# A change to a kernel

A Trainium2 kernel in raw Bass. Each change is traced through the code before it is run; then its result is given, and at the end why.

## The inputs

The reference program's inputs, by name, type and shape:

~~~text
L0_attn_x: float32 [8, 512, 128]
L0_attn_w_qkv: float32 [384, 128]
L0_attn_w_out: float32 [128, 128]
L0_attn_b_out: float32 [128]
L0_ffn_gate_w: float32 [8, 128]
L0_ffn_w1: float32 [8, 128, 352]
L0_ffn_w2: float32 [8, 352, 128]
L0_ffn_w3: float32 [8, 128, 352]
L0_ffn_sw1: float32 [128, 192]
L0_ffn_sw2: float32 [192, 128]
L0_ffn_sw3: float32 [128, 192]
L0_c: float32 [8, 128]
L0_wmod: float32 [128, 768]
L1_attn_wq_lat: float32 [128, 32]
L1_attn_wk_lat: float32 [128, 32]
L1_attn_wv_lat: float32 [128, 32]
L1_attn_wq_heads: float32 [32, 128]
L1_attn_wk_heads: float32 [32, 128]
L1_attn_wv_heads: float32 [32, 128]
L1_attn_w_proj: float32 [128, 128]
L1_attn_b_proj: float32 [128]
L1_ffn_Wr: float32 [128, 8]
L1_ffn_W1: float32 [8, 128, 128]
L1_ffn_W2: float32 [8, 128, 128]
L1_c: float32 [8, 128]
L1_wmod: float32 [128, 768]
~~~

## The kernel

This version passes the check below. Parts that the changes do not touch are left out, as marked.

~~~python
from contextlib import ExitStack
import numpy as np
import concourse.bass as bass
from concourse import mybir
F32 = mybir.dt.float32
BF16 = mybir.dt.bfloat16
U32 = mybir.dt.uint32
ALU = mybir.AluOpType
ACT = mybir.ActivationFunctionType
AX = mybir.AxisListType
NB, S, D = 8, 512, 128
NT = S // 128
N = 2 * NB
H, DH = 16, 8
E = 8
NG = H // 4
NSTK = 4
NES = 8
NST = 4
NMT = 2 * (2 * S) // 128 + E - 1
NXL = (NMT + 3) // 4
KA, KB = 6 * DH, 6 * DH + 3
PLACES = [[(0, 1, 3), (3, 2, 2), (4, 1, 1)], [(2, 1, 3), (1, 4, 2), (0, 1, 1)]]
# ... lines 24 to 27 left out
ONES = float(np.array([0x3F803F80], np.uint32).view(np.float32)[0])
W0 = {"q": 0, "k": 128, "v": 256, "o": 384, "g": 512}
W0N = 520
W1 = {"lat": 0, "q": 128, "k": 256, "v": 384, "o": 512, "g": 640}
# ... lines 32 to 34 left out
        self.eng, self.seen = eng, {}
    def wait_ge(self, sem, value):
        if self.seen.get(sem.name, 0) < value:
            self.eng.wait_ge(sem, value)
            self.seen[sem.name] = value
SHIFT = {"t": -0.12, "s": 1.02, "p": -0.35, "stack": -0.35, "pv": 0.11, "f": 0.37, "d": 1.41, "x": 1.14, "max": -0.38, "r": 0.26, "rr": 0.26, "u": -0.15, "g": -0.96, "bscore": -0.08, "expo": -0.08}
# ... lines 41 to 47 stand in the diff
        self.work = {}
    def add(self, engine, key, weight, urgency, after=(), lag=None, mode="full", opens=0, closes=()):
        lag = self.LAG[engine] if lag is None else lag
        family, i = key[0].split("_")[0], key[1] if len(key) > 1 else None
        urgency += SHIFT.get(family, 0.0)
        if i in range(NB, N):
            urgency += LATE.get(family, 0.0)
        if i in range(N - 3, N):
            urgency += LAST.get(family, 0.0)
        self.work[key] = (engine, weight, round(urgency, 3), after, lag, mode, opens, closes)
# ... lines 58 to 67 left out
        left, ready = {}, {}
# ... lines 69 to 78 left out
        held, mode, moved = {}, None, 0.0
        todo = {e: [] for e in self.LAG}
# ... lines 81 to 136 left out
def after_t(i):
    return ("t_rv" if T_ON_DVE[i] else "t_res", i)
# ... lines 139 to 141 left out
def plan():
    p = Plan()
    add = p.add
    def load(name, urgency, lag, cost=0.6, after=()):
        add("SP", ("ld", name), cost, urgency, after, lag=lag)
    load("x0", -10.0, 3.0)
    load("c0", -9.9, 3.0)
    load("w0", -9.8, 3.0)
# ... lines 150 to 157 stand in the diff
        load(name, 1.0 + 0.1 * n, 4.0, after=[("stack", 1, 1)])
    add("POOL", ("c_more", 0), 5.5, 0.0, [("p_lo", 0, 1)])
    add("POOL", ("c_more", 1), 5.0, 0.5, [("c_more", 0), ("p_lo", 1, 1)])
    for c in range(2):
        for h in range(2):
# ... lines 163 to 168 stand in the diff
        u = -9.0 + 10.2 * l
        add("ACT", ("m_ld", l), 0.95, -10.0 + 10.4 * l, [("score", 0, 0, 0, 0)] if l else [], lag=5.0)
# ... lines 171 to 173 left out
        add("DVE", ("m_out", l), 0.2, u, [("m_mm", l)], closes=[("m_mm", l)])
        add("DVE", ("m_one", l), 0.14, u, [("m_out", l)])
# ... lines 176 to 209 stand in the diff
                for t in range(NT):
                    n = S if big else 128 * (t + 1)
# ... lines 212 to 224 left out
        exps = []
        for g in range(NG):
            f = g // 2
            for j in range(NT):
                u = i + 1.0 + 0.25 * g + 0.0625 * j
                n = S if big else S - 128 * j
                m = NT * (NG * i + g) + j - NES // 2
# ... lines 232 to 238 stand in the diff
                add("PE", ("pv", i, g, j), 0.12 + 0.86 * n / 512, u + 0.06, exps[-2:] + [("p_vs", i)] + ([("pv", i, g, j - 1)] if j else []), mode="cols", opens=int(j == 0))
            add("ACT", ("u_copy", i, g), 0.49, u + 0.1, [("pv", i, g, 3), ("u_st", i - (g < 2), (g - 2) % NG)], closes=[("pv", i, g, 0)])
# ... lines 241 to 244 left out
        add("SP", ("t_st", i), 0.4, u, [("t_rc", i)], lag=1.2)
        add("SP", ("t_ld", i), 0.6, u, [("t_st", i), ("t_o", i - 1)], lag=2.8)
# ... lines 247 to 253 stand in the diff
        else:
            add("POOL", after_t(i), 2.6, u, [("t_add", i), ("t_gt", i)])
# ... lines 256 to 262 stand in the diff
        add("PE", ("f_gate", i), 0.88, u, [("f_ht", i)], opens=1)
        add("DVE", ("f_lg", i), 0.58, u, [("f_gate", i), ("f_idx", i - 1)], closes=[("f_gate", i)])
        add("ACT", ("f_exp", i), 0.14, u, [("f_lg", i)])
        add("DVE", ("f_top", i), 0.95, u, [("f_exp", i), ("r_keep", i - 1), ("d_comb", i - 1)])
        add("DVE", ("f_idx", i), 1.1, u, [("f_top", i), ("c_more", 1)])
        if big:
# ... lines 269 to 275 stand in the diff
                add("ACT", ("s_th", i, n), 0.49, u, [("s_up", i, n, 0), ("s_gate", i - 1, n), ("m_gm", 1)])
                add("DVE", ("s_gate", i, n), 0.6, u, [("s_th", i, n), ("s_dn", i - 1), ("m_gm", 0)], closes=[("s_up", i, n, 0)])
# ... lines 278 to 282 left out
        if big and i % 2:
            q = i // 2
            u = i + 2.45
# ... lines 286 to 298 stand in the diff
                    if j % 12 == 0:
                        add("SP", ("x_reg", q, h), 1.0, u - 0.35, [("rr_tex", q), ("x_w", q - (h == 0), NMT - 1 if h == 0 else 11)], lag=0.1)
                    L = j // 4
# ... lines 302 to 308 stand in the diff
                            [("x_turn", q, L), ("x_up", q, j - 5, 1) if L > 1 else ("x_up", q - 1, NMT - 4 if L == 0 else NMT - 1, 1),
# ... lines 310 to 323 left out
                    add("ACT", ("x_y", q, j), 0.16, u, [("x_dn", q, j), ("m_st", 0)]
# ... lines 325 to 330 stand in the diff
                add("SP", ("g_gc", i0), 0.6, u - 0.3, [("m_st", 0), ("g_x", i0 - 1)], lag=5.0)
# ... lines 332 to 340 stand in the diff
            add("DVE", ("d_comb", i), 0.43, u, [("f_idx", i), ("d_y", i - 2, E - 1) if i < N - 1 else ("x_dn", *last_in(1))])
            for e in range(E):
# ... lines 343 to 345 left out
                old = [("s_dn", NB - 1), ("s_gate", NB - 1, 0), ("s_gate", NB - 1, 1)]
# ... lines 347 to 369 left out
def program(nc, xin, cT, wm, w0, we, ws, w1, wr1, wr2, bo, out):
    ctx = ExitStack()
    with ctx:
        def sb(name, shape, dt=F32):
            return ctx.enter_context(nc.sbuf_tensor(name, shape, dt))
        def dram(name, shape, dt=F32):
            return nc.dram_tensor(name, shape, dt, kind="Internal").ap()
        X = sb("X", [128, NB * NT, D])
        w0s = sb("w0s", [128, W0N])
        w1s = sb("w1s", [128, W1N])
        fs = sb("fs", [128, 640])
        wst = [sb(f"wst{i}", [128, 3, 384]) for i in range(NST)]
# ... lines 382 to 390 left out
        half = sb("half", [128, NT])
        QS = [sb(f"QS{i}", [128, 4, S], BF16) for i in range(NSTK)]
        KS = [sb(f"KS{i}", [128, 4, S], BF16) for i in range(NSTK)]
        VS = [sb(f"VS{i}", [128, NT, H, 9]) for i in range(3)]
        ES = [sb(f"ES{i}", [128, 2, S]) for i in range(NES)]
        US = [sb(f"US{i}", [128, S]) for i in range(2)]
        OT = sb("OT", [128, S])
# ... lines 398 to 402 left out
        mv = sb("mv", [128, 2, NT, 2])
# ... lines 404 to 413 stand in the diff
        hs = [sb(f"hs{i}", [128, 4, D]) for i in range(2)]
# ... lines 415 to 432 left out
        before = sb("before", [128, 128], BF16)
# ... lines 434 to 447 left out
        psum = ctx.enter_context(nc.psum_tensor("ps", [128, 8, 512], F32))
# ... lines 449 to 453 left out
        d_q = [dram(f"d_q{i}", [6, H * DH, S], BF16) for i in range(N)]
        d_k = [dram(f"d_k{i}", [6, H * DH, S], BF16) for i in range(N)]
# ... lines 456 to 459 left out
        d_h = [dram(f"d_h{i}", [NMT * 128, D]) for i in range(2)]
# ... lines 461 to 466 stand in the diff
        todo, bank, emptied, _ = plan()
        DMAS = {"stack": (4, 4), "max_st": (2, 1), "max_ld": (4, 2), "u_st": (2, 1), "u_ld": (1, 2), "t_st": (1, 1),
                "t_ld": (1, 1), "t_gt": (2, 1), "x_ld": (2, 1), "x_w": (NST, 1), "x_st": (2, 1), "g_gc": (1, 1), "m_st": (2, 1), "m_ld": (2, 2)}
        nth, total = {}, {}
        for e in todo:
            for k in todo[e]:
# ... lines 473 to 484 stand in the diff
            for c in range(2):
                s["r_sc", n, c] = ctx.enter_context(nc.semaphore(f"r_sc{n}{c}"))
        for name in ("t_mul", "r_hm", "rstd_a"):
            s[name] = ctx.enter_context(nc.semaphore(name))
        rstd_a = {u: 2 * n + 1 for n, u in enumerate(u for u in todo["POOL"] if u[0] in ("p_rstd", "f_rstd"))}
        for n in range(8):
            s["g_ga", n] = ctx.enter_context(nc.semaphore(f"g_ga{n}"))
# ... lines 492 to 499 stand in the diff
            return s[k[0]], nth[k]
        def slot(*k):
            return s[k[0], (nth[k] - 1) % DMAS[k[0]][0]]
        def ps(*k):
            return psum[:, bank[k][0], :]
# ... lines 505 to 512 left out
        def _(eng):
            q = Queue(eng)
            def open_banks(u):
                q.wait_ge(*on("c_ps"))
                for k in emptied[u]:
                    q.wait_ge(*on(*k))
            for u in todo["PE"]:
                k = u[0]
                if k in ("p_turn", "f_turn"):
# ... lines 522 to 525 left out
                    for t in range(NT):
                        mm = eng.transpose(ps(*u)[:, 128 * t:128 * t + 128], xn[w][:, t, :], ident[:, :])
                    mm.then_inc(s[k], 1)
                elif k == "m_mm":
# ... lines 530 to 533 left out
                    for c in range(6):
                        mm = eng.matmul(ps(*u)[:, 8 * c:8 * c + 8], wms[l][c // 3][:, 128 * (c % 3):128 * (c % 3) + 128],
                                        cs[:, l, 0, :], start=True, stop=True)
                    mm.then_inc(s["m_mm"], 1)
                elif k == "m_gm":
# ... lines 539 to 542 left out
                    for n, c in enumerate((2, 3, 4, 5)):
# ... lines 544 to 570 stand in the diff
                    i, f, pr, t = u[1:]
                    n, m = S if i < NB else 128 * (t + 1), (2 * i + f) % NSTK
                    q.wait_ge(*on("stack", i, f))
                    open_banks(u)
                    for a in range(2):
                        r = 64 * a
                        mm = eng.matmul(psum[:, bank[u][a], 0:n], QS[m][r:r + KA, pr, 128 * t:128 * t + 128],
                                        KS[m][r:r + KA, pr, 0:n], start=True, stop=i < NB)
                    if i >= NB:
                        q.wait_ge(s["ld", "c_code"], 32)
                        for a in range(2):
                            r = 64 * a
                            mm = eng.matmul(psum[:, bank[u][a], n - 128:n], codeq[r:r + 64, :], codek[r:r + 64, :],
                                            start=False, stop=True)
                    mm.then_inc(s["score"], 1)
# ... lines 586 to 590 left out
                elif k == "bscore":
# ... lines 592 to 597 stand in the diff
                        mm = eng.matmul(psum[:, bank[u][a], 0:S - q0], KS[m][r:r + KB, pr, 128 * j:128 * j + 128],
                                        QS[m][r:r + KB, pr, q0:S], start=True, stop=i < NB)
                    if i >= NB:
                        for a in range(2):
                            r = 64 * a
                            mm = eng.matmul(psum[:, bank[u][a], 0:128], codek[r:r + 64, :], codeq[r:r + 64, :],
                                            start=False, stop=True)
                    mm.then_inc(s["bscore"], 1)
                elif k == "pv":
# ... lines 607 to 612 left out
                    for a in range(4):
                        q.wait_ge(*on("expo", i, g // 2, g % 2, j, a // 2))
                        mm = eng.matmul(psum[32 * a:32 * a + 9, b, q0:S], VS[i % 3][:, j, 4 * g + a, :],
# ... lines 616 to 692 left out
                elif k == "d_dn":
# ... lines 694 to 697 left out
                    for t in range(NT):
                        mm = eng.matmul(ps(*u)[:, 128 * t:128 * t + 128], hd[e % 2][:, 128 * t:128 * t + 128], r2[:, e, :],
# ... lines 700 to 702 left out
        def _(eng):
            q = Queue(eng)
            own = ctx.enter_context(nc.semaphore("own"))
            n_own = 0
            for u in todo["DVE"]:
                k = u[0]
# ... lines 709 to 717 stand in the diff
                    eng.scalar_tensor_tensor(out=cs[:, l, 1, :], in0=cs[:, l, 0, :], scalar=1.0, in1=cs[:, l, 2, :],
                                             op0=ALU.add, op1=ALU.mult).then_inc(own, 1)
                    n_own += 1
                    q.wait_ge(own, n_own)
                    eng.tensor_scalar(cs[:, l, 0, :], cs[:, l, 1, :], 0.5, None, ALU.mult).then_inc(s[k], 1)
# ... lines 723 to 735 left out
                elif k == "m_fin":
# ... lines 737 to 757 stand in the diff
                    b = i % NB
                    if w == 1:
                        q.wait_ge(*on(*after_t(i)))
                    elif i < NB:
                        q.wait_ge(*on("ld", f"x{b}"))
                    else:
                        q.wait_ge(s["g_x"], 2 * (i - NB + 1))
# ... lines 765 to 773 left out
                    ins.then_inc(s[k], 1)
# ... lines 775 to 783 stand in the diff
                    q.wait_ge(*on("score", i, f, pr, t))
# ... lines 785 to 816 left out
                    eng.tensor_tensor(yT[:, :, :], ps("t_mm", i).rearrange("p (t f) -> p t f", t=NT),
                                      bos[:, l:l + 1, :].broadcast_to([128, NT, 128]), ALU.add).then_inc(s[k], 1)
# ... lines 819 to 1041 left out
        def _(eng):
            q = Queue(eng)
            for u in todo["ACT"]:
# ... lines 1045 to 1053 left out
                elif k in ("p_norm", "f_norm"):
# ... lines 1055 to 1061 left out
                    if w == 1 and i == 0:
                        q.wait_ge(*on("m_st", 1))
# ... lines 1064 to 1067 left out
                elif k in ("p_ht", "f_ht"):
                    w, i = (0, u[1]) if k == "p_ht" else (1, u[1])
# ... lines 1070 to 1081 stand in the diff
                        q.wait_ge(*on("f_gate", i - 2))
                        if i - 2 < NB:
# ... lines 1084 to 1086 left out
                        else:
                            q.wait_ge(*on("d_up", i - 2, E - 1))
# ... lines 1089 to 1112 stand in the diff
                    if i >= 3:
                        q.wait_ge(*on("pv", i - 3, NG - 1, NT - 1))
                    q.wait_ge(*on("p_v", i))
                    eng.activation(VS[i % 3][:, :, :, 0:8], ps("p_v", i).rearrange("p (t h d) -> p t h d", t=NT, h=H),
                                   ACT.Copy).then_inc(s[k], 1)
# ... lines 1118 to 1138 left out
                    eng.activation(US[g % 2][:, :], ps("pv", i, g, 0), ACT.Copy).then_inc(s[k], 1)
# ... lines 1140 to 1199 left out
        def _(eng):
            q = Queue(eng)
            c_pool, c_more = s["c_pool"], s["c_more"]
            for u in todo["POOL"]:
# ... lines 1204 to 1238 left out
                elif k in ("p_rstd", "f_rstd"):
# ... lines 1240 to 1242 left out
                    if i:
                        q.wait_ge(*on(("p_norm", "f_norm")[w], i - 1))
# ... lines 1245 to 1247 left out
                    eng.tensor_tensor(rs[:, w, 1, :], rs[:, w, 0, :], half[:, :], ALU.pow).then_inc(s["rstd_a"], 1)
                    q.wait_ge(s["rstd_a"], rstd_a[u] + 1)
                    eng.tensor_tensor(rs[:, w, 2, :], rs[:, w, 2, :], rs[:, w, 1, :], ALU.mult).then_inc(s[k], 1)
# ... lines 1251 to 1257 stand in the diff
                    q.wait_ge(*on("t_gt", i))
                    eng.tensor_tensor(yT[:, :, :], yT[:, :, :], GTs[i][:, 0:1, :].broadcast_to([128, NT, 128]),
                                      ALU.mult).then_inc(s["t_mul"], 1)
# ... lines 1261 to 1263 left out
                elif k == "r_hx":
                    i = u[1]
                    g = GTs[i]
                    q.wait_ge(*on("f_norm", i))
                    q.wait_ge(*on("t_gt", i))
                    if i < 2:
                        q.wait_ge(*on("m_st", 0))
                    else:
                        p = i // 2 - 1
                        for c in range(2):
                            q.wait_ge(s["r_sc", p % 2, c], 128 * (p // 2 + 1))
                    eng.tensor_tensor(hx[i % 2][:, :, :], xn[1][:, :, :], g[:, 2:3, :].broadcast_to([128, NT, 128]),
                                      ALU.mult).then_inc(s["r_hm"], 1)
                    q.wait_ge(s["r_hm"], nth[u])
                    eng.tensor_tensor(hx[i % 2][:, :, :], hx[i % 2][:, :, :], g[:, 1:2, :].broadcast_to([128, NT, 128]),
                                      ALU.add).then_inc(s[k], 1)
                elif k == "r_sc":
                    p, t8, c = u[1:]
                    q.wait_ge(*on("rr_pos", p))
                    q.wait_ge(*on("r_hx", 2 * p + t8 // NT))
# ... lines 1284 to 1291 stand in the diff
                        bounds_check=NMT * 128 - 1).then_inc(s["r_sc", p % 2, c], 16)
                elif k == "s_x":
                    i, b = u[1], u[1] % NB
                    q.wait_ge(*on("s_y", i))
                    q.wait_ge(*on("t_gt", i))
                    eng.tensor_tensor(yS[:, :, :], yS[:, :, :], GTs[i][:, 3:4, :].broadcast_to([128, NT, 128]),
                                      ALU.mult).then_inc(s[k], 1)
# ... lines 1299 to 1301 left out
                elif k == "g_ga":
                    i, t, c = u[1:]
                    n, p, t8 = NT * i + t, i // 2, NT * (i % 2) + t
                    m = 2 * (n % 4) + c
                    for L in range(NXL - 2, NXL):
# ... lines 1307 to 1314 stand in the diff
                        bounds_check=NMT * 128 - 1).then_inc(s["g_ga", m], 16)
                elif k == "g_x":
                    i = u[1]
                    q.wait_ge(*on("g_w", i, NT - 1))
                    q.wait_ge(*on("g_gc", i))
                    eng.tensor_tensor(cv[:, :, :], cv[:, :, :], GC[:, :].unsqueeze(1).broadcast_to([128, NT, 128]),
                                      ALU.mult).then_inc(s[k], 1)
# ... lines 1322 to 1349 left out
        def _(eng):
# ... lines 1351 to 1356 left out
            for u in todo["SP"]:
                k = u[0]
                if k == "ld":
                    to, of = loads[u[1]]
# ... lines 1361 to 1365 left out
                elif k == "c_h":
# ... lines 1367 to 1369 left out
                    for a in range(12 * h, 12 + (NMT - 12) * h, 4):
                        n = min(4, NMT - a)
                        eng.dma_start(hv[:, a:a + n, :], hs[0][:, 0:n, :]).then_inc(s["ld", f"c_h{c}"], 16)
                elif k == "m_st":
# ... lines 1374 to 1398 stand in the diff
                elif k == "max_st":
# ... lines 1400 to 1441 left out
                elif k == "t_ld":
                    i = u[1]
                    q.wait_ge(*on("t_st", i))
                    if i:
                        q.wait_ge(*on("t_o", i - 1))
                    rv = d_r[i]
                    eng.dma_start(DR[:, :], bass.AP(tensor=rv.tensor, offset=rv.offset,
                                                    ap=[[S, H], [0, DH], [1, S]])).then_inc(slot(*u), 16)
                elif k == "x_ld":
                    p, L = u[1:]
                    n = min(4, NMT - 4 * L)
                    for c in range(2):
                        q.wait_ge(s["r_sc", p % 2, c], 128 * (p // 2 + 1))
                    if p or L > 1:
                        q.wait_ge(*on("x_turn", p - (L < 2), (L - 2) % NXL))
                    else:
                        q.wait_ge(s["ld", "c_h0"], 96)
                    eng.dma_start(hs[(NXL * p + L) % 2][:, 0:n, :], d_h[p % 2].rearrange("(a p) f -> p a f", p=128)[:, 4 * L:4 * L + n, :]).then_inc(slot(*u), 16)
# ... lines 1460 to 1464 left out
                elif k == "x_w":
# ... lines 1466 to 1471 stand in the diff
                elif k == "x_st":
                    p, L = u[1:]
                    n = min(4, NMT - 4 * L)
                    q.wait_ge(*on("x_y", p, 4 * L + n - 1))
                    eng.dma_start(d_y[p].rearrange("(a p) f -> p a f", p=128)[:, 4 * L:4 * L + n, :],
                                  ys[(NXL * p + L) % 2][:, 0:n, :]).then_inc(slot(*u), 16)
# ... lines 1478 to 1484 left out
def kernel(**inputs):
# ... lines 1486 to 1491 left out
    def cols(w, n):
        out = _np.zeros((128, n), w.dtype)
        out[:w.shape[0], :w.shape[1]] = w
        return out
    pairs = _np.arange(128).reshape(8, 2, 8).transpose(2, 1, 0).reshape(128)
# ... lines 1497 to 1503 stand in the diff
        h[32 * n:32 * n + 32] = x[f"L1_attn_w{name}_heads"]
        heads.append(h if name == "v" else h[:, pairs])
    w1 = _np.concatenate([lat] + heads + [x["L1_attn_w_proj"], x["L1_ffn_Wr"]], 1)
# ... lines 1507 to 1514 left out
    ws = _np.concatenate([x["L0_ffn_sw1"], x["L0_ffn_sw3"], rows[:128], rows[128:]], 1)
# ... lines 1516 to 1529 left out
    for name, a in args.items():
        a = _np.ascontiguousarray(a)
        arrays[name] = a
        aps.append(nc.dram_tensor(name, a.shape, _mybir.dt.from_np(a.dtype), kind="ExternalInput").ap())
# ... lines 1534 to 1537 left out
~~~

## The check

Each version is built for the chip and then run in the instruction-level simulator with its race detector on. The run must end, and the outputs must be finite and agree with the reference within bounds. A version can fail by a data race, a semaphore race, a deadlock, NaN or inf, wrong values, a read of memory that it has not written, or a refusal by the build. The simulator fills memory that was never written with NaN and refuses most reads of bytes that still belong to an earlier tile. The race detector takes semaphore waits and drains, with what follows from them, as order. Queue order serves between TensorE's matmuls and transposes, except in the row-tile case below; on another engine it does not order a compute instruction's write after an earlier compute instruction's read, whatever the distance. It also counts as data races, when nothing orders them, two engines on one PSUM bank and 32-partition quadrant, reads included; two matmuls from different row tiles of one tiling mode into one bank and quadrant; and two Pool instructions in which different Q7 cores both read or both write the same 16 partitions, the cores being counted from each operand's start partition. A wait on an engine's compute instruction covers its earlier compute instructions. Most reads of SBUF or PSUM bytes last written under another tensor's name are refused, padding included.

## Change 1, to the kernel above

~~~diff
--- before.py
+++ after.py
@@ -41,7 +41,7 @@
 LATE = {"d": -0.05, "f": -0.22, "score": 0.12, "rowmax": 0.12, "t": 0.43, "max": 0.24, "g": 0.05, "u": 0.82, "s": -0.66}
 LAST = {"max": -0.05, "r": -0.08, "rr": -0.08, "pv": 0.15, "u": 1.18, "d": 0.19, "score": -0.02, "rowmax": -0.02, "g": -0.13}
 class Plan:
-    MOVES = {"stack": 2.7, "p_store": 3.4, "u_st": 0.8, "u_ld": 1.0, "t_ld": 0.8, "t_gt": 0.8, "x_ld": 1.06, "x_st": 1.06,
+    MOVES = {"stack": 3.8, "p_store": 0.8, "u_st": 0.8, "u_ld": 1.0, "t_ld": 0.8, "t_gt": 0.8, "x_ld": 1.06, "x_st": 1.06,
              "x_w": 2.0, "c_h": 3.2, "ld": 1.0, "r_sc": 0.27, "g_ga": 0.27, "d_out": 1.0}
     LAG = {"PE": 0.48, "DVE": 0.31, "ACT": 0.33, "POOL": 0.25, "SP": 1.8}
     def __init__(self):
@@ -150,8 +150,9 @@
     load("x1", -9.6, 3.0)
     add("POOL", ("c_pool",), 2.6, -10.0)
     add("DVE", ("c_ps",), 3.4, -10.0)
+    add("DVE", ("c_one",), 1.2, -1.0, [("m_one", 0)])
     for m in range(NSTK):
-        add("DVE", ("c_ks", m), 2.3, -1.0 + 0.3 * m, [("p_sub", 0, 1) if m else ("p_stats", 0)])
+        add("SP", ("c_ks", m), 0.8, 0.1 + 0.1 * m, [("c_one",)], lag=2.5)
     for b in range(2, NB):
         load(f"x{b}", b - 1.0, 5.0, after=[("stack", b - 1, 1)])
     for n, name in enumerate(("bo", "c1", "fs")):
@@ -163,6 +164,8 @@
             add("SP", ("c_h", c, h), 1.8, 2.8 + c + 0.3 * h, [("c_more", 0), ("score", 2 + c, 1, 1 + 2 * h, 0)], lag=5.0)
     add("SP", ("c_code",), 1.2, 4.5, [("c_more", 1), ("score", 4, 0, 0, 0)], lag=5.0)
     load("w1", 5.0, 8.0, after=[("score", 5, 0, 0, 0)])
+    add("PE", ("w_mm",), 0.75, 6.5, [("ld", "w1")], opens=1)
+    add("ACT", ("w_cp",), 0.4, 6.5, [("w_mm",)], closes=[("w_mm",)])
     load("r1", 6.0, 8.0, after=[("score", 6, 0, 0, 0)])
     load("r2", 7.0, 8.0, after=[("score", 7, 0, 0, 0)])
     for l in range(2):
@@ -176,34 +179,32 @@
         u = 1.1 + 0.2 * l
         add("PE", ("m_gm", l), 2.5, u, [("m_mm", l), ("score", 0, 0, 0, 0)], opens=1)
         add("DVE", ("m_gc", l), 0.6, u, [("m_gm", l)], closes=[("m_gm", l)])
-        add("DVE", ("m_fin", l), 3.0, u + 0.1, [("m_gc", l)])
+        add("DVE", ("m_fin", l), 1.8, u + 0.1, [("m_gc", l)])
         add("SP", ("m_st", l), 0.6, u + 0.1, [("m_fin", l)])
     for i in range(N):
         l, b = i // NB, i % NB
         big = l == 0
         add("DVE", ("p_stats", i), 1.19, i - 0.2, [("ld", f"x{b}") if big else ("g_x", i - NB), ("p_norm", i - 1), ("stack", i - 2, 1)])
         add("POOL", ("p_rstd", i), 1.9, i - 0.2, [("p_stats", i), ("c_pool",)])
-        add("ACT", ("p_norm", i), 0.9, i - 0.1, [("p_rstd", i), ("p_turn", i - 1)])
-        add("PE", ("p_turn", i), 0.45, i, [("p_norm", i), ("c_pool",), ("m_one", l), ("p_v", i - 1), ("p_proj", i - 1, 1), ("p_lat", i - 1)], opens=1)
-        add("ACT", ("p_ht", i), 0.67, i, [("p_turn", i), ("m_one", l)] + ([("p_v", i - 1), ("p_proj", i - 1, 0), ("p_proj", i - 1, 1)] if i <= NB else [("p_lat", i - 1)]), closes=[("p_turn", i)])
+        add("ACT", ("p_norm", i), 1.5, i - 0.1, [("p_rstd", i), ("p_turn", i - 1)])
+        add("PE", ("p_turn", i), 0.45, i, [("p_norm", i), ("c_pool",), ("m_one", l), ("p_v", i - 1), ("p_proj", i - 1, 1)], opens=1)
+        add("ACT", ("p_ht", i), 0.67, i, [("p_turn", i), ("m_one", l), ("p_v", i - 1), ("p_proj", i - 1, 0), ("p_proj", i - 1, 1)], closes=[("p_turn", i)])
         x = ("p_ht", i)
-        if not big:
-            add("PE", ("p_lat", i), 0.95, i, [("p_ht", i), ("ld", "w1")], opens=1)
-            add("ACT", ("p_latc", i), 0.49, i, [("p_lat", i)] + ([("p_v", i - 1), ("p_proj", i - 1, 0), ("p_proj", i - 1, 1)] if i > NB else []), closes=[("p_lat", i)])
-            x = ("p_latc", i)
+        ready = [("ld", "w0") if big else ("w_cp",)]
         for n in range(2):
             u = i + 0.05 + 0.05 * n
-            add("PE", ("p_proj", i, n), 0.95, u, [x, ("ld", f"w{l}"), ("p_store", i - 1, n), ("p_sub", i - 1 + n, 1 - n)], opens=1)
-            add("ACT", ("p_hi", i, n), 0.49, u, [("p_proj", i, n), ("p_store", i - 1, n)])
-            add("DVE", ("p_sub", i, n), 0.6, u, [("p_hi", i, n), ("p_lo", i - 1 + n, 1 - n)], closes=[("p_proj", i, n)])
+            add("PE", ("p_proj", i, n), 0.95, u, [x] + ready, opens=1)
+            add("ACT", ("p_hi", i, n), 0.49, u, [("p_proj", i, n)] + [("p_store", i - 1, n, c) for c in range(3)])
+            add("DVE", ("p_sub", i, n), 0.6, u, [("p_hi", i, n), ("p_lo", i - 1, n)], closes=[("p_proj", i, n)])
             add("ACT", ("p_mid", i, n), 0.52, u, [("p_sub", i, n)])
             add("POOL", ("p_lo", i, n), 1.16, u, [("p_mid", i, n)])
-            add("SP", ("p_store", i, n), 1.9, u, [("p_lo", i, n)], lag=2.6)
-        add("PE", ("p_v", i), 0.95, i + 0.15, [x, ("ld", f"w{l}"), ("pv", i - 3, NG - 1, 3)], opens=1)
+            for c, of in enumerate(("p_hi", "p_mid", "p_lo")):
+                add("SP", ("p_store", i, n, c), 0.63, u, [(of, i, n)], lag=2.6)
+        add("PE", ("p_v", i), 0.95, i + 0.15, [x] + ready + [("pv", i - 3, NG - 1, 3)], opens=1)
         add("ACT", ("p_vs", i), 0.49, i + 0.15, [("p_v", i), ("c_more", 0), ("pv", i - 3, NG - 1, 3)], closes=[("p_v", i)])
         for f in range(2):
             add("SP", ("stack", i, f), 2.1, i + 0.2 + 0.1 * f,
-                [("p_store", i, 0), ("p_store", i, 1), ("c_ks", (2 * i + f) % NSTK), ("bscore", i - 2, f, 1, NT - 1, 1)], lag=3.4)
+                [("p_store", i, n, c) for n in range(2) for c in range(3)] + [("bscore", i - 2, f, 1, NT - 1, 1)], lag=3.4)
         for f in range(2):
             done = []
             for pr in range(4):
@@ -232,7 +233,7 @@
                 old = [("pv", m // (NT * NG), m // NT % NG, m % NT)]
                 for pp in range(2):
                     add("PE", ("bscore", i, f, g % 2, j, pp), 0.01 + 0.22 * n / 512 + 0.06 * (not big), u + 0.03 * pp,
-                        [("max_ld", i, f)] + exps[-2:-1] + old, mode="half", opens=2)
+                        [("max_ld", i, f)] + [("c_ks", m) for m in range(NSTK) if i == 0] + exps[-2:-1] + old, mode="half", opens=2)
                     add("ACT", ("expo", i, f, g % 2, j, pp), 0.06 + 2 * n * 0.00083, u + 0.03 * pp,
                         [("bscore", i, f, g % 2, j, pp)] + old, closes=[("bscore", i, f, g % 2, j, pp)])
                     exps.append(("expo", i, f, g % 2, j, pp))
@@ -247,7 +248,7 @@
         add("SP", ("t_gt", i), 0.5, u - 0.5, [("m_st", l)] + ([("s_x", i - 2), ("r_hx", i - 2), after_t(i - 2), ("d_x", i - 2)]
             if i < N - 1 else [("x_dn", *last_in(0))]), lag=4.0)
         add("DVE", ("t_o", i), 0.61, u, [("t_ld", i)])
-        add("PE", ("t_mm", i), 0.95, u, [("t_o", i), ("ld", f"w{l}"), ("ld", "bo"), after_t(i - 1)], opens=1)
+        add("PE", ("t_mm", i), 0.95, u, [("t_o", i), ("ld", "bo"), after_t(i - 1)], opens=1)
         add("DVE", ("t_add", i), 0.61, u, [("t_mm", i), ("ld", "bo"), after_t(i - 1)], closes=[("t_mm", i)])
         if T_ON_DVE[i]:
             add("DVE", after_t(i), 1.4, u, [("t_add", i), ("t_gt", i)])
@@ -256,7 +257,7 @@
         u = i + 2.15
         add("DVE", ("f_stats", i), 1.19, u, [after_t(i), ("f_norm", i - 1)])
         add("POOL", ("f_rstd", i), 1.9, u, [("f_stats", i)])
-        add("ACT", ("f_norm", i), 0.9, u, [("f_rstd", i), ("f_turn", i - 1), ("r_hx", i - 1)])
+        add("ACT", ("f_norm", i), 1.5, u, [("f_rstd", i), ("f_turn", i - 1), ("r_hx", i - 1)])
         old = [("s_up", i - 2, 1, 1), ("f_gate", i - 2), ("d_up", i - 2, E - 1)] if i < N - 1 else [("x_dn", *last_in(0))]
         add("PE", ("f_turn", i), 0.45, u, [("f_norm", i)] + old, opens=1)
         add("ACT", ("f_ht", i), 0.67, u, [("f_turn", i)] + old, closes=[("f_turn", i)])
@@ -269,7 +270,7 @@
             q = i // 2
             u = i + 2.4
             add("DVE", ("r_keep", i), 0.25, u, [("f_idx", i), ("rr_pos", (i - 1) // 2 if i % 2 == 0 else -1), ("g_w", 2 * q - 3, NT - 1)])
-            add("POOL", ("r_hx", i), 2.6, u, [("f_norm", i), ("t_gt", i), ("m_st", 0)] + [("r_sc", q - 1, 7, 1), ("r_sc", q - 1, 7, 0)])
+            add("POOL", ("r_hx", i), 2.6, u, [("f_norm", i), ("t_gt", i), ("m_st", 0)] + [("r_sc", q - 1, n, c) for n in (6, 7) for c in range(2)])
             for n in range(2):
                 u = i + 2.4 + 0.15 * n
                 add("PE", ("s_up", i, n, 0), 0.9, u, [("f_ht", i), ("ld", "fs"), ("s_dn", i - 1), ("s_gate", i - 1, n)], opens=1)
@@ -286,13 +287,13 @@
             add("DVE", ("rr_oh", q), 0.14, u, [("r_keep", i - 1), ("r_keep", i)])
             add("PE", ("rr_mm", q), 0.3, u, [("rr_oh", q), ("c_more", 1)], opens=1)
             add("DVE", ("rr_a", q), 0.91, u, [("rr_mm", q)], closes=[("rr_mm", q)])
-            add("DVE", ("rr_pos", q), 2.15, u, [("rr_a", q), ("g_ga", 2 * q - 3, NT - 1, 1)])
+            add("DVE", ("rr_pos", q), 3.4, u, [("rr_a", q), ("g_ga", 2 * q - 3, NT - 1, 1)])
             add("DVE", ("rr_tex", q), 0.95, u, [("rr_pos", q), ("x_reg", q - 2, 1)])
-            last = two = ("rr_pos", q)
+            sent = [("rr_pos", q)] * 4
             for t in range(8):
                 for c in range(2):
-                    add("POOL", ("r_sc", q, t, c), 1.28, u, [two, ("rr_pos", q), ("r_hx", i - (t < NT)), ("c_h", q % 2, 1), ("x_ld", q - 2, NXL - 1)], lag=2.1)
-                    two, last = last, ("r_sc", q, t, c)
+                    add("POOL", ("r_sc", q, t, c), 1.28, u, [sent[-4], ("rr_pos", q), ("r_hx", i - (t < NT)), ("c_h", q % 2, 1), ("x_ld", q - 2, NXL - 1)], lag=2.1)
+                    sent.append(("r_sc", q, t, c))
             u = i + 2.6
             for h in range(2):
                 for j in range(12 * h, 12 if h == 0 else NMT):
@@ -302,7 +303,7 @@
                     u = i + 2.6 + 2.0 * j / NMT
                     if j % 4 == 0:
                         n = min(4, NMT - j)
-                        add("SP", ("x_ld", q, L), 0.45, u - 0.2, [two, last]
+                        add("SP", ("x_ld", q, L), 0.45, u - 0.2, sent[-4:]
                             + [("x_turn", q, L - 2) if L > 1 else ("x_turn", q - 1, NXL - 2 + L)], lag=3.1)
                         add("PE", ("x_turn", q, L), 0.11 * n, u - 0.15, [("x_ld", q, L), ("x_up", q, j - 5, 1) if L > 1 else ("x_up", q - 1, NMT - 4 if L == 0 else NMT - 1, 1)], opens=1)
                         add("ACT", ("x_hst", q, L), 0.06 + 0.11 * n, u - 0.15,
@@ -325,6 +326,7 @@
                         + [("x_st", q, L - 2) if L > 1 else ("x_st", q - 1, NXL - 2 + L)], closes=[("x_dn", q, j)])
                     if j % 4 == 3 or j == NMT - 1:
                         add("SP", ("x_st", q, L), 0.45, u, [("x_y", q, j)])
+            sent = [("x_st", q, NXL - 1)] * 4
             for c in range(2):
                 i0 = i - 1 + c
                 u = i + 4.7 + 0.3 * c
@@ -332,9 +334,9 @@
                 for t in range(NT):
                     n2 = (i0 - 1, t)
                     for k in range(2):
-                        add("POOL", ("g_ga", i0, t, k), 1.28, u, [("x_st", q, L) for L in range(NXL)] + [two, ("g_w",) + n2], lag=2.1)
-                        two, last = last, ("g_ga", i0, t, k)
-                    add("DVE", ("g_w", i0, t), 0.58, u, [two, last, ("g_x", i0 - 1), ("m_st", 1)])
+                        add("POOL", ("g_ga", i0, t, k), 1.28, u, [("x_st", q, L) for L in range(NXL)] + [sent[-4], ("g_w",) + n2], lag=2.1)
+                        sent.append(("g_ga", i0, t, k))
+                    add("DVE", ("g_w", i0, t), 0.75, u, sent[-2:] + [("g_x", i0 - 1), ("m_st", 1)])
                 add("POOL", ("g_x", i0), 2.6, u, [("g_w", i0, NT - 1), ("g_gc", i0), ("s_x", i0)])
         if not big:
             u = i + 2.35
@@ -404,10 +406,9 @@
         rs = sb("rs", [128, 2, 3, NT])
         xn = [sb(f"xn{i}", [128, NT, D]) for i in range(2)]
         hP = sb("hP", [128, S])[:, :]
-        lat = sb("lat", [128, S])[:, :]
         hF = [sb(f"hF{i}", [128, S]) for i in range(2)]
         sp = [sb(f"sp{i}", [128, 3, S], BF16) for i in range(2)]
-        sr = sb("sr", [128, S])
+        sr = [sb(f"sr{i}", [128, S]) for i in range(2)]
         GT = [sb(f"GT{i}", [128, 4, 128]) for i in range(2)]
         GC = sb("GC", [128, 128])
         hx = [sb(f"hx{i}", [128, NT, D]) for i in range(2)]
@@ -461,6 +462,7 @@
         d_y = [dram(f"d_y{i}", [NMT * 128, D]) for i in range(NB // 2)]
         xv = xin.rearrange("b (t p) d -> p (b t) d", p=128)
         ov = out.rearrange("b (t p) d -> p (b t) d", p=128)
+        ones = wst[3][0:32, :, :].rearrange("p a b -> p (a b)")[:, 0:1024]
         wms = [[hd[0], hd[1]], [tt[0], tt[1]]]
         gat = [[hx[0][0:NB, :, :], hx[1][0:NB, :, :], ys[0][0:NB, :, :]],
                [cv[0:NB, :, :], xn[1][0:NB, :, :], ys[1][0:NB, :, :]]]
@@ -473,12 +475,12 @@
                 total[k[0]] = nth[k] = total.get(k[0], 0) + 1
         s = {}
         for k in total:
-            if k not in DMAS and k not in ("ld", "p_store", "r_sc", "g_ga", "d_out", "c_h", "c_code"):
+            if k not in DMAS and k not in ("ld", "p_store", "r_sc", "g_ga", "d_out", "c_h", "c_code", "c_ks"):
                 s[k] = ctx.enter_context(nc.semaphore(k))
         for k, (slots, _) in DMAS.items():
             for m in range(slots):
                 s[k, m] = ctx.enter_context(nc.semaphore(f"{k}{m}"))
-        for name in [k[1] for k in todo["SP"] if k[0] == "ld"] + ["c_h0", "c_h1", "c_code", "out"]:
+        for name in [k[1] for k in todo["SP"] if k[0] == "ld"] + ["c_h0", "c_h1", "c_code", "c_ks", "out"]:
             s["ld", name] = ctx.enter_context(nc.semaphore(f"ld_{name}"))
         for n in range(2):
             s["p_store", n] = ctx.enter_context(nc.semaphore(f"p_store{n}"))
@@ -492,8 +494,6 @@
         def on(*k):
             if k[0] == "ld":
                 return s[k], 16
-            if k[0] == "p_store":
-                return s["p_store", k[2]], 48 * (k[1] + 1)
             if k[0] in DMAS:
                 slots, n = DMAS[k[0]]
                 return s[k[0], (nth[k] - 1) % slots], 16 * n * ((nth[k] - 1) // slots + 1)
@@ -544,27 +544,27 @@
                         mm = eng.matmul(ps(*u)[0:8, 128 * n:128 * n + 128], cs[:, l, 0, :],
                                         wms[l][c // 3][:, 128 * (c % 3):128 * (c % 3) + 128], start=True, stop=True)
                     mm.then_inc(s["m_gm"], 1)
-                elif k == "p_lat":
-                    i = u[1]
+                elif k == "w_mm":
                     q.wait_ge(*on("ld", "w1"))
-                    q.wait_ge(*on("p_ht", i))
-                    open_banks(u)
-                    eng.matmul(ps(*u), w1s[:, W1["lat"]:W1["lat"] + 128], hP, start=True, stop=True).then_inc(s[k], 1)
+                    open_banks(u)
+                    eng.matmul(ps(*u)[:, 0:384], w1s[:, W1["lat"]:W1["lat"] + 128], w1s[:, W1["q"]:W1["q"] + 384],
+                               start=True, stop=True).then_inc(s[k], 1)
                 elif k == "p_proj":
                     i, n = u[1:]
-                    W, ws, src = (W0, w0s, hP) if i < NB else (W1, w1s, lat)
+                    W, ws = (W0, w0s) if i < NB else (W1, w1s)
                     c0 = W["qk"[n]]
-                    q.wait_ge(*on("ld", "w0" if i < NB else "w1"))
-                    q.wait_ge(*on("p_ht" if i < NB else "p_latc", i))
-                    open_banks(u)
-                    eng.matmul(ps(*u), ws[:, c0:c0 + 128], src[:, :], start=True, stop=True).then_inc(s[k], 1)
+                    q.wait_ge(*(on("ld", "w0") if i < NB else on("w_cp")))
+                    q.wait_ge(*on("p_ht", i))
+                    open_banks(u)
+                    eng.matmul(ps(*u), ws[:, c0:c0 + 128], hP, start=True, stop=True).then_inc(s[k], 1)
                 elif k == "p_v":
                     i = u[1]
-                    W, ws, src = (W0, w0s, hP) if i < NB else (W1, w1s, lat)
-                    q.wait_ge(*on("p_ht" if i < NB else "p_latc", i))
+                    W, ws = (W0, w0s) if i < NB else (W1, w1s)
+                    q.wait_ge(*(on("ld", "w0") if i < NB else on("w_cp")))
+                    q.wait_ge(*on("p_ht", i))
                     open_banks(u)
                     for t in range(NT):
-                        mm = eng.matmul(ps(*u)[:, 128 * t:128 * t + 128], src[:, 128 * t:128 * t + 128],
+                        mm = eng.matmul(ps(*u)[:, 128 * t:128 * t + 128], hP[:, 128 * t:128 * t + 128],
                                         ws[:, W["v"]:W["v"] + 128], start=True, stop=True)
                     mm.then_inc(s[k], 1)
                 elif k == "score":
@@ -592,6 +592,7 @@
                     i, f, g, j, pp = u[1:]
                     pr, q0, m = 2 * g + pp, 0 if i < NB else 128 * j, (2 * i + f) % NSTK
                     q.wait_ge(*on("max_ld", i, f))
+                    q.wait_ge(s["ld", "c_ks"], 32 * NSTK)
                     open_banks(u)
                     for a in range(2):
                         r = 64 * a
@@ -709,9 +710,8 @@
                 if k == "c_ps":
                     eng.memset(hd[1][64:128, 384:512], 0.0)
                     eng.memset(psum[:, :, :], 0.0).then_inc(s[k], 1)
-                elif k == "c_ks":
-                    eng.memset(KS[u[1]][32:64, :, :].bitcast(F32), ONES)
-                    eng.memset(KS[u[1]][96:128, :, :].bitcast(F32), ONES).then_inc(s[k], 1)
+                elif k == "c_one":
+                    eng.memset(ones, ONES).then_inc(s[k], 1)
                 elif k == "m_s2":
                     l = u[1]
                     q.wait_ge(*on("m_th", l))
@@ -737,21 +737,16 @@
                     l = u[1]
                     g0, g1, g2 = gat[l]
                     q.wait_ge(*on("m_gc", l))
-                    eng.tensor_scalar(g1, g0, -1.0, None, ALU.mult).then_inc(own, 1)
-                    n_own += 1
-                    q.wait_ge(own, n_own)
-                    eng.tensor_tensor(g1, g1, g0, ALU.max).then_inc(own, 1)
-                    n_own += 1
-                    q.wait_ge(own, n_own)
-                    eng.tensor_scalar(g1, g1, 0.25, None, ALU.max)
-                    eng.tensor_scalar(g2, g0, 0.0, 2.0, ALU.is_ge, ALU.mult).then_inc(own, 1)
-                    n_own += 1
-                    q.wait_ge(own, n_own)
-                    eng.tensor_scalar(g2, g2, -1.0, None, ALU.add).then_inc(own, 1)
-                    n_own += 1
-                    q.wait_ge(own, n_own)
-                    for c in (0, 3):
-                        eng.tensor_tensor(g0[:, c, :], g2[:, c, :], g1[:, c, :], ALU.mult)
+                    two = slice(0, 4, 3)
+                    eng.scalar_tensor_tensor(out=g1[:, two, :], in0=g0[:, two, :], scalar=-1.0, in1=g0[:, two, :],
+                                             op0=ALU.mult, op1=ALU.max)
+                    eng.tensor_scalar(g2[:, two, :], g0[:, two, :], 0.0, -0.5, ALU.is_ge, ALU.add).then_inc(own, 1)
+                    n_own += 1
+                    q.wait_ge(own, n_own)
+                    eng.tensor_scalar(g1[:, two, :], g1[:, two, :], 0.25, 2.0, ALU.max, ALU.mult).then_inc(own, 1)
+                    n_own += 1
+                    q.wait_ge(own, n_own)
+                    eng.tensor_tensor(g0[:, two, :], g2[:, two, :], g1[:, two, :], ALU.mult)
                     eng.tensor_scalar(g0[:, 2, :], g0[:, 2, :], 1.0, None, ALU.add).then_inc(s[k], 1)
                 elif k in ("p_stats", "f_stats"):
                     w, i = (0, u[1]) if k == "p_stats" else (1, u[1])
@@ -775,9 +770,9 @@
                 elif k == "p_sub":
                     i, n = u[1:]
                     q.wait_ge(*on("p_hi", i, n))
-                    if 2 * i + n:
-                        q.wait_ge(*on("p_lo", i - 1 + n, 1 - n))
-                    eng.tensor_tensor(sr[:, :], ps("p_proj", i, n), sp[n][:, 0, :], ALU.subtract).then_inc(s[k], 1)
+                    if i:
+                        q.wait_ge(*on("p_lo", i - 1, n))
+                    eng.tensor_tensor(sr[n][:, :], ps("p_proj", i, n), sp[n][:, 0, :], ALU.subtract).then_inc(s[k], 1)
                 elif k == "rowmax":
                     i, f, pr, t = u[1:]
                     n = S if i < NB else 128 * (t + 1)
@@ -1070,12 +1065,10 @@
                     l, b = i // NB, i % NB
                     ks, kc, turn = (0, 1, "p_turn") if w == 0 else (3, 4, "f_turn")
                     q.wait_ge(*on("m_one", l))
-                    if w == 0 and 0 < i <= NB:
+                    if w == 0 and i:
                         q.wait_ge(*on("p_v", i - 1))
                         for n in range(2):
                             q.wait_ge(*on("p_proj", i - 1, n))
-                    elif w == 0 and i:
-                        q.wait_ge(*on("p_lat", i - 1))
                     if w == 1 and i == N - 1:
                         q.wait_ge(*on("x_dn", *last_in(0)))
                     elif w == 1 and i >= 2:
@@ -1089,24 +1082,19 @@
                     q.wait_ge(*on(turn, i))
                     eng.activation(hP if w == 0 else hFs[i], ps(turn, i), ACT.Identity, bias=mods[:, l, ks, b:b + 1],
                                    scale=mods[:, l, kc, b:b + 1]).then_inc(s[k], 1)
-                elif k == "p_latc":
-                    i = u[1]
-                    q.wait_ge(*on("p_lat", i))
-                    if i > NB:
-                        q.wait_ge(*on("p_v", i - 1))
-                        for n in range(2):
-                            q.wait_ge(*on("p_proj", i - 1, n))
-                    eng.activation(lat, ps("p_lat", i), ACT.Copy).then_inc(s[k], 1)
+                elif k == "w_cp":
+                    q.wait_ge(*on("w_mm"))
+                    eng.activation(w1s[:, W1["q"]:W1["q"] + 384], ps("w_mm")[:, 0:384], ACT.Copy).then_inc(s[k], 1)
                 elif k == "p_hi":
                     i, n = u[1:]
                     if i:
-                        q.wait_ge(*on("p_store", i - 1, n))
+                        q.wait_ge(s["p_store", n], 48 * i)
                     q.wait_ge(*on("p_proj", i, n))
                     eng.activation(sp[n][:, 0, :], ps("p_proj", i, n), ACT.Copy).then_inc(s[k], 1)
                 elif k == "p_mid":
                     i, n = u[1:]
                     q.wait_ge(*on("p_sub", i, n))
-                    eng.activation(sp[n][:, 1, :], sr[:, :], ACT.Copy).then_inc(s[k], 1)
+                    eng.activation(sp[n][:, 1, :], sr[n][:, :], ACT.Copy).then_inc(s[k], 1)
                 elif k == "p_vs":
                     i = u[1]
                     q.wait_ge(s["c_more"], 3)
@@ -1251,7 +1239,7 @@
                 elif k == "p_lo":
                     i, n = u[1:]
                     q.wait_ge(*on("p_mid", i, n))
-                    eng.tensor_tensor(sp[n][:, 2, :], sr[:, :], sp[n][:, 1, :], ALU.subtract).then_inc(s[k], 1)
+                    eng.tensor_tensor(sp[n][:, 2, :], sr[n][:, :], sp[n][:, 1, :], ALU.subtract).then_inc(s[k], 1)
                 elif k == "t_res":
                     i, b = u[1], u[1] % NB
                     q.wait_ge(*on("t_add", i))
@@ -1284,8 +1272,8 @@
                     q.wait_ge(s["ld", f"c_h{p % 2}"], 96)
                     if p >= 2:
                         q.wait_ge(*on("x_ld", p - 2, NXL - 1))
-                    if t8:
-                        q.wait_ge(s["r_sc", p % 2, c], 128 * (p // 2) + 16 * t8)
+                    if t8 >= 2:
+                        q.wait_ge(s["r_sc", p % 2, c], 128 * (p // 2) + 16 * (t8 - 1))
                     eng.indirect_dma_start(
                         out=d_h[p % 2][:, :], out_offset=bass.IndirectOffsetOnAxis(ap=pos[p % 2][:, c, t8:t8 + 1], axis=0),
                         in_=hx[t8 // NT][:, t8 % NT, :], in_offset=None,
@@ -1307,8 +1295,8 @@
                         q.wait_ge(*on("x_st", p, L))
                     if n >= 4:
                         q.wait_ge(*on("g_w", i - 1, t))
-                    if n:
-                        q.wait_ge(s["g_ga", 2 * ((n - 1) % 4) + c], 16 * ((n - 1) // 4 + 1))
+                    if n >= 2:
+                        q.wait_ge(s["g_ga", 2 * ((n - 2) % 4) + c], 16 * ((n - 2) // 4 + 1))
                     eng.indirect_dma_start(
                         out=gr[m][:, :], out_offset=None, in_=d_y[p][:, :],
                         in_offset=bass.IndirectOffsetOnAxis(ap=pos[p % 2][:, c, t8:t8 + 1], axis=0),
@@ -1374,25 +1362,26 @@
                     l = u[1]
                     q.wait_ge(*on("m_fin", l))
                     eng.dma_start(d_g[l], gat[l][0]).then_inc(slot(*u), 16)
+                elif k == "c_ks":
+                    q.wait_ge(*on("c_one"))
+                    for a in range(2):
+                        eng.dma_start(KS[u[1]][64 * a + KA:64 * a + KB, :, :].rearrange("k h t -> k (h t)"),
+                                      ones[0:KB - KA, :].bitcast(BF16)).then_inc(s["ld", k], 16)
                 elif k == "p_store":
-                    i, n = u[1:]
-                    q.wait_ge(*on("p_hi", i, n))
-                    q.wait_ge(*on("p_mid", i, n))
-                    q.wait_ge(*on("p_lo", i, n))
-                    to = (d_q, d_k)[n][i]
-                    for c, (r, step, reps) in enumerate(PLACES[n]):
-                        eng.dma_start(bass.AP(tensor=to.tensor, offset=to.offset + r * 128 * S, ap=[[S, 128], [step * 128 * S, reps], [1, S]]),
-                                      sp[n][:, c:c + 1, :].broadcast_to([128, reps, S])).then_inc(s["p_store", n], 16)
+                    i, n, c = u[1:]
+                    q.wait_ge(*on(("p_hi", "p_mid", "p_lo")[c], i, n))
+                    to, (r, step, reps) = (d_q, d_k)[n][i], PLACES[n][c]
+                    eng.dma_start(bass.AP(tensor=to.tensor, offset=to.offset + r * 128 * S, ap=[[S, 128], [step * 128 * S, reps], [1, S]]),
+                                  sp[n][:, c:c + 1, :].broadcast_to([128, reps, S])).then_inc(s["p_store", n], 16)
                 elif k == "stack":
                     i, f = u[1:]
                     m = (2 * i + f) % NSTK
                     if i >= 2:
                         q.wait_ge(*on("bscore", i - 2, f, 1, NT - 1, 1))
-                    q.wait_ge(*on("c_ks", m))
                     for n in range(2):
-                        q.wait_ge(*on("p_store", i, n))
-                    for a in range(2):
-                        for to, of in ((KS, d_k[i]), (QS, d_q[i])):
+                        q.wait_ge(s["p_store", n], 48 * (i + 1))
+                    for h in range(2):
+                        for a, to, of in ((h, KS, d_k[i]), (1 - h, QS, d_q[i])):
                             eng.dma_start(to[m][64 * a:64 * a + KA, :, :].rearrange("k h t -> k (h t)"), bass.AP(
                                 tensor=of.tensor, offset=of.offset + (8 * a + 4 * f) * S,
                                 ap=[[H * S, KA], [1, 4 * S]])).then_inc(slot(*u), 16)
@@ -1466,6 +1455,8 @@
                     p, j = u[1:]
                     if NMT * p + j >= NST:
                         q.wait_ge(*on("x_dn", *tile_before(p, j, NST)))
+                    elif j == 3:
+                        q.wait_ge(s["ld", "c_ks"], 32 * NSTK)
                     v = eng.snap(tiles[j % 12], min_val=0, max_val=7 * 128)
                     eng.dma_start(wst[(NMT * p + j) % NST][:, :, :].rearrange("p a b -> p (a b)"),
                                   we[bass.ds(v, 128), :]).then_inc(slot(*u), 16)
@@ -1497,7 +1488,7 @@
     wqkv = x["L0_attn_w_qkv"]
     w0 = _np.concatenate([wqkv[0:128].T[:, pairs], wqkv[128:256].T[:, pairs], wqkv[256:384].T,
                           x["L0_attn_w_out"].T, x["L0_ffn_gate_w"].T], 1)
-    lat = cols(_np.concatenate([x["L1_attn_wq_lat"], x["L1_attn_wk_lat"], x["L1_attn_wv_lat"]], 1), 128)
+    lat = cols(_np.concatenate([x["L1_attn_wq_lat"], x["L1_attn_wk_lat"], x["L1_attn_wv_lat"]], 1).T, 128)
     heads = []
     for n, name in enumerate(("q", "k", "v")):
         h = _np.zeros((128, 128), f)
~~~

### Trace

1. The hunks in order.
   - `MOVES`: cost figures only.
   - Plan: new `c_one`, and `c_ks` moves to SP.
   - Plan: new `w_mm` and `w_cp`, one PSUM bank.
   - Plan: `p_lat` and `p_latc` go, `p_store` is split in three, and the `p_proj` and `p_sub` dependencies change.
   - Plan: `bscore` gains `c_ks`, and `t_mm` loses its `("ld", f"w{l}")` dependency.
   - Plan: `r_hx`, `r_sc`, `x_ld` and `g_ga` use `sent[-4]`.
   - Buffers: `lat` goes, `sr` becomes two, `ones` is a view of `wst[3]`.
   - Semaphores: `c_ks` becomes a load semaphore, and `on` loses its `p_store` case.
   - PE: `w_mm`, `p_proj`, `p_v`, `bscore`.
   - DVE: `c_one`, `m_fin`, `p_sub`.
   - ACT: `p_ht`, `w_cp`, `p_hi`, `p_mid`. POOL: `p_lo`, `r_sc`, `g_ga`.
   - SP: `c_ks`, `p_store`, `stack` order, `x_w`. Host: `lat` is transposed.

2. Space. `lat` was 512 fp32, 2048 bytes per partition, and the second `sr` is 2048 bytes. The net change is zero.

3. `ones`. `wst[3][0:32]` flattens to 1152 columns, of which 1024 are kept. `ones[0:KB - KA, :].bitcast(BF16)` has KB-KA = 51-48 = 3 rows of 2048 bf16. The destination `KS[m][64a+48:64a+51]` flattens to 4*512 = 2048. The shapes agree, and `c_one` writes every byte under the name `wst3`. Does an expert load overwrite it too early? The first write of `wst[3]` by `x_w` is p=0, j=3, since (23*0+3)%4 = 3, and that trip waits `s["ld", "c_ks"]` at 128. Four `c_ks` units of two DMAs give 8*16 = 128, so the wait is for the full total.

4. Rows of `KS`. `stack` writes rows 0-47 and 64-111, and `c_ks` writes 48-50 and 112-114. They are disjoint. `score` reads KA rows; `bscore` reads KB rows and waits 128 first. Rows 51-63 are no longer written, and neither printed matmul reads them.

5. `p_store`. Each (i, n) issues three DMAs of 16 on `s["p_store", n]`. `stack` waits 48*(i+1) and `p_hi` waits 48*i. For i=0 the total is 48; for i=15 it is 768. A DMA of round i+1 needs `p_hi(i+1)`, which waited 48*(i+1), so all of round i had landed. Each wait is met only by a full round. `p_mid` and `p_lo` write `sp[n]` slices 1 and 2 after that same `p_hi`, so the old DMA reads are finished.

6. `sr[n]`. `p_sub(i, n)` waits `p_lo(i-1, n)`, which itself waited `p_mid(i-1, n)`. Both readers of the old bytes are covered, and the two values of n use separate buffers. `p_sub` also waits `p_hi`, so ACT and DVE do not read the bank together.

7. Folded weights. `w_mm` has lhsT = transposed latent weights [latent, d] and rhs = heads [latent, 384], giving lat @ heads. The former path was heads.T @ (lat.T @ h), the same product. The output is 384 fp32, 1536 bytes, within one bank. `w_cp` overwrites columns 128-511 after `w_mm`; `p_proj` and `p_v` for i >= 8 wait `w_cp`. Does `hP` lose a guard with `p_lat` gone? `p_ht(i)` now waits `p_v(i-1)` and both `p_proj(i-1)` for every i >= 1, so every printed reader is covered.

8. `m_fin`. g1 = max(-g0, g0) and g2 = (g0>=0)-0.5, one `own` wait; then g1 = 2*max(g1, 0.25), another wait; then g0 = g2*g1. For g0 = -0.1: g1 = 0.5, g2 = -0.5, product -0.25. The old form gave -1*0.25. Planes 0 and 3 match. The unwritten planes of g1 and g2 are not read here, and `m_st` stores only g0. The `own` wait covers the earlier `scalar_tensor_tensor` on the same engine.

9. `stack`. h=0 issues (a=0, KS) and (a=1, QS); h=1 issues the other two. There are four DMAs of 16, as `DMAS` says. Nothing is lost.

10. `g_ga`. For n >= 2 the wait is `s["g_ga", 2 * ((n - 2) % 4) + c]` at `16 * ((n - 2) // 4 + 1)`. n=2 waits semaphore 0+c at 16; n=3 waits 2+c at 16; n=6 waits 4+c at 32... checking: (6-2)%4 = 0, so n=6 waits semaphore 0+c at 32.

11. That slip in step 10 is settled by the formula: semaphore 0+c at 32. Can two DMAs be in flight on one semaphore? n and n-4 share one. Issue of n follows the wait for n-2, and also `g_w(i-1, t)`, which by the plan consumes gather n-4. In-flight gathers n-1 and n therefore sit on different semaphores. The relaxation to two outstanding per c keeps one semaphore each.

12. `r_sc`. Its semaphore is `s["r_sc", p % 2, c]`, without t8 in the name. The old wait was 16*t8, so each scatter on that semaphore was issued only after every earlier one had landed. The new lines are `if t8 >= 2:` and `q.wait_ge(s["r_sc", p % 2, c], 128 * (p // 2) + 16 * (t8 - 1))`. Trips for p=0, c=0: t8=0 issues with no wait on the semaphore; t8=1 issues with none either; t8=2 waits for 16. At that point both scatter 0 and scatter 1 may be in flight, with 32 increments to come.

13. Is 16 then a statement about scatter 0? The Trainium skill's DMA page says the participating engines post their +1 independently, and that with two DMAs in flight on one semaphore a wait can pass before the earlier one has landed because the later one's completions fill the count. Ten from scatter 0 and six from scatter 1 meet it. Queue order is no help, since the same page says completion is not ordered between DMAs.

14. Does another wait close it? Between t8=0 and t8=2 the printed Pool waits are `rr_pos`, `r_hx`, the `c_h` load and, for p >= 2, `x_ld`; none concerns scatter 0 or 1. The other c uses another semaphore. At t8=7 the wait is 96 with scatters 5 and 6 possibly outstanding, and for p=2 the t8=2 wait is 144 after a base of 128: the same shape. The final waits of 128 in `x_ld` and `r_hx` are full totals and are sound, so the data itself is consumed safely.

15. Weighing. The projections, `m_fin`, `ones`, the folded weights and `g_ga` close on printed lines. The `r_sc` throttle waits for an intermediate value that different increments can meet, on every schedule, from t8=2 of the first pair on. Since later readers wait for full totals, neither wrong values nor a data race should follow from it. The forecast is a semaphore race at the `r_sc` wait. What remains uncertain is whether the detector objects to a wait used only to limit traffic.

Verdict before the run: it fails with a semaphore race (chance of passing: 12 in 100).

### Result

The version failed with a semaphore race.

~~~text
SemaphoreRace: Pool (I-14416) waits for semaphore $237 r_sc00 >= 16, which can be met by Pool (I-14404) (incremented it to 16) and also by Pool (I-14410) (incremented it to 32): on hardware the wait may pass after either.
~~~

## Trying a fix

Steps 12 to 14 found this fault. On `r_sc00`, I-14404 and I-14410 are scatters 0 and 1 of pair 0, c=0; I-14416 is scatter 2, whose wait for 16 comes from the `16 * (t8 - 1)` line. Indexing the same four semaphores by `t8 % 2` separates the two outstanding scatters without adding semaphores.

~~~diff
--- before.py
+++ after.py
@@ -1260,5 +1260,6 @@
                         p = i // 2 - 1
                         for c in range(2):
-                            q.wait_ge(s["r_sc", p % 2, c], 128 * (p // 2 + 1))
+                            for a in range(2):
+                                q.wait_ge(s["r_sc", a, c], 64 * (p + 1))
                     eng.tensor_tensor(hx[i % 2][:, :, :], xn[1][:, :, :], g[:, 2:3, :].broadcast_to([128, NT, 128]),
                                       ALU.mult).then_inc(s["r_hm"], 1)
@@ -1273,10 +1274,9 @@
                     if p >= 2:
                         q.wait_ge(*on("x_ld", p - 2, NXL - 1))
-                    if t8 >= 2:
-                        q.wait_ge(s["r_sc", p % 2, c], 128 * (p // 2) + 16 * (t8 - 1))
+                    q.wait_ge(s["r_sc", t8 % 2, c], 64 * p + 16 * (t8 // 2))
                     eng.indirect_dma_start(
                         out=d_h[p % 2][:, :], out_offset=bass.IndirectOffsetOnAxis(ap=pos[p % 2][:, c, t8:t8 + 1], axis=0),
                         in_=hx[t8 // NT][:, t8 % NT, :], in_offset=None,
-                        bounds_check=NMT * 128 - 1).then_inc(s["r_sc", p % 2, c], 16)
+                        bounds_check=NMT * 128 - 1).then_inc(s["r_sc", t8 % 2, c], 16)
                 elif k == "s_x":
                     i, b = u[1], u[1] % NB
@@ -1441,5 +1441,6 @@
                     n = min(4, NMT - 4 * L)
                     for c in range(2):
-                        q.wait_ge(s["r_sc", p % 2, c], 128 * (p // 2 + 1))
+                        for a in range(2):
+                            q.wait_ge(s["r_sc", a, c], 64 * (p + 1))
                     if p or L > 1:
                         q.wait_ge(*on("x_turn", p - (L < 2), (L - 2) % NXL))
~~~

Each scatter now waits for every earlier increment of its own semaphore, and scatters of the other parity count elsewhere. A pair adds 64 to each semaphore, so `r_hx` and `x_ld` wait for full totals of `64 * (p + 1)`; later increments are ordered after those counted. The largest value stays 256 and no semaphore is added. The risks are a left-out wait with the old count, which could deadlock, and a second fault that this message hid. Chance of passing: 79 in 100.

The patched version passed the check.

The pass confirms that the four re-indexed semaphores and their waits satisfy the detector; the patched version was not run on a chip. The patch cures the fault and keeps two scatters per c in flight, giving up nothing of the change. The left-out wait on the old count, which the forecast feared, did not show as a deadlock. `g_ga` already has a semaphore per outstanding gather and needs no such repair.

## Why change 1 failed

The rule comes from the Trainium skill's DMA page: engines finish independently, so two DMAs in flight on one semaphore can fill a count together. A later increment is safe only if ordered after the wait or after the increments that the wait counted. Before the change, `if t8:` with `16 * t8` above the base awaited the full total issued on the shared semaphore.

On a chip the wait could pass early (not run). Data is likely unharmed: the readers of `d_h` and the rewriting of `hx` wait for full totals, so only the throttle loosens.

The trace in hindsight. The forecast was right. Steps 12 and 13 decided it. Step 10's "n=6 waits 4+c at 32" is false, as the step itself found: (6-2)%4 = 0 gives semaphore 0+c at 32. Step 1 says that `r_hx`, `r_sc`, `x_ld` and `g_ga` use `sent[-4]`; only `r_sc` and `g_ga` do, while `x_ld` takes the slice `sent[-4:]` and `r_hx` names its four `r_sc` units directly. Step 14's "final waits of 128" holds only for p=0 and 1; for p=2 and 3 the formula gives 256, still a full total. Step 11 leans on `g_w`, whose body is left out, but the n-2 waits alone close it, since issuing n-2 required n-4. The result settles step 15's doubt: the detector does object to a wait that only limits traffic. The patched version passed, so this message hid no second fault that the check finds.

To carry over. When a throttle on DMAs is loosened so that more are in flight, check for every wait that each increment which it does not count is ordered after the wait or after the increments that it counts. Here a semaphore for each in-flight slot, awaited at the full total issued on it so far, gives that order.
